# A change to a kernel

A Trainium2 kernel in raw Bass. Each change is traced through the code before it is run; then its result is given, and at the end why.

## The inputs

From the reference program:

~~~python
kernel_name = 'mk_decoder_postln_d1_seqx_r4_30d2fc'
~~~

The reference program's inputs, by name, type and shape:

~~~text
x: float32 [64, 128, 256]
ctx_1024: float32 [64, 128, 256]
L0_attn_W_q: float32 [256, 256]
L0_attn_b_q: float32 [256]
L0_attn_W_k: float32 [256, 256]
L0_attn_b_k: float32 [256]
L0_attn_W_v: float32 [256, 256]
L0_attn_b_v: float32 [256]
L0_attn_W_o: float32 [256, 256]
L0_attn_b_o: float32 [256]
L0_xattn_Wq_c: float32 [256, 256]
L0_xattn_bq_c: float32 [256]
L0_xattn_Wk_s: float32 [256, 256]
L0_xattn_bk_s: float32 [256]
L0_xattn_Wv_s: float32 [256, 256]
L0_xattn_bv_s: float32 [256]
L0_xattn_Wq_s: float32 [256, 256]
L0_xattn_bq_s: float32 [256]
L0_xattn_Wk_c: float32 [256, 256]
L0_xattn_bk_c: float32 [256]
L0_xattn_Wv_c: float32 [256, 256]
L0_xattn_bv_c: float32 [256]
L0_xattn_Wg: float32 [256, 512]
L0_xattn_bg: float32 [256]
L0_ffn_norm_weight: float32 [256]
L0_ffn_router_weight: float32 [16, 256]
L0_ffn_router_bias: float32 [16]
L0_ffn_fc1_weight: float32 [16, 1024, 256]
L0_ffn_fc1_bias: float32 [16, 1024]
L0_ffn_fc2_weight: float32 [16, 256, 1024]
L0_ffn_fc2_bias: float32 [16, 256]
~~~

## The kernel

This version passes the check below. Parts that the changes do not touch are left out, as marked.

~~~python
from contextlib import ExitStack
import concourse.bass as bass
from concourse import mybir
F32 = mybir.dt.float32
F32R = mybir.dt.float32r
BF16 = mybir.dt.bfloat16
I32 = mybir.dt.int32
ALU = mybir.AluOpType
ACT = mybir.ActivationFunctionType
AX_X = mybir.AxisListType.X
P = 128
B = 64
T = 128
D = 256
DC = D // P
H = 16
HD = D // H
N = B * T
G = 2
NG = B // G
GT = G * T
E = 16
F = 1024
FC = F // P
CAP = N // E
# ... lines 26 to 28 left out
SLOT_LO = 32
SLOT_HI = CAP // SLOT_LO
MASKED = -1e30
UNITS = 4
# ... lines 33 to 38 stand in the diff
def need(engine, semaphore, value):
    if isinstance(value, int) and value <= 0:
        return
    engine.wait_ge(semaphore, value)
def decoder_attention(nc, d, x2_dram, rows_dram, logits_dram, probs):
    with ExitStack() as ctx:
        def sb(name, shape, dt=F32):
            return ctx.enter_context(nc.sbuf_tensor(name, shape, dt))
        def sem(name):
            return ctx.enter_context(nc.semaphore(name))
# ... lines 49 to 51 left out
        wx = sb("wx", [P, 2, 2, DC, D], F32R)
        wxv = sb("wxv", [P, 2, 2, DC, VW], F32R)
# ... lines 54 to 58 left out
        values = shared[:, 4 * GT:4 * GT + G * 2 * VW].rearrange("p (g s n) -> p g s n", g=G, s=2)
        bqkv = sb("bqkv", [P, 3 * D])
        bo = sb("bo", [P, D])
        bxv = sb("bxv", [P, 2, VW])
# ... lines 63 to 66 left out
        folded_bias = sb("folded_bias", [P, 2, DC])
# ... lines 68 to 72 left out
        minus_half = sb("minus_half", [P, 1])
        eps_col = sb("eps_col", [P, 1])
# ... lines 75 to 96 left out
        stats = sb("stats", [P, 2, 6])
        mv1 = sb("mv1", [P, 2, 2])
        rstd1 = sb("rstd1", [P, 2, 1])
        x1 = sb("x1", [P, G, D])
# ... lines 101 to 109 stand in the diff
        xprobs_T = sb("xprobs_T", [P, 2, 2, T])
        mixed = sb("mixed", [P, 2, 2, D])
# ... lines 112 to 128 left out
        bank = [ctx.enter_context(nc.psum_tensor(f"bank{k}", [P, 512], F32)) for k in range(8)]
# ... lines 130 to 135 left out
        consts = sem("consts")
# ... lines 137 to 173 left out
        rstd1_ready = sem("rstd1_ready")
        x1_ready = sem("x1_ready")
# ... lines 176 to 181 stand in the diff
        fold_columns = sem("fold_columns")
        columns_high = sem("columns_high")
        columns_ready = sem("columns_ready")
        feat_done = sem("feat_done")
        feat_act = sem("feat_act")
        feat_dve = sem("feat_dve")
        xv_done = sem("xv_done")
# ... lines 189 to 195 stand in the diff
        xprobsT_done = sem("xprobsT_done")
        xprobsT_ready = sem("xprobsT_ready")
# ... lines 198 to 228 left out
        def hold_pool(pool):
            pool.tensor_tensor(pool_pad[:], eps_col[0:1, :], eps_col[0:1, :], ALU.add)
        block = ctx.enter_context(nc.Block())
# ... lines 232 to 238 stand in the diff
            for tile, src in W_PARTS:
                width = 1
                for n in tile.shape[2:]:
                    width *= n
                yield tile, src, at, width
                at += width
        W_STAGED = WCOLS - 4 * DC * D
        wx_raw = shared[:, W_STAGED:WCOLS].rearrange("p (k c n) -> p k c n", k=4, c=DC)
        def part(tile, a):
# ... lines 248 to 254 left out
        def exists(g):
            return not isinstance(g, int) or 0 <= g < NG
# ... lines 257 to 268 left out
        def _(sp):
# ... lines 270 to 298 left out
            def body(i):
# ... lines 300 to 315 left out
                if exists(i - 2):
                    for j in range(G):
                        n = G * (i - 2) + j
                        need(sp, row_ready, n + 1)
                        sp.dma_start(rows_dram[:, bass.ts(n, 1), :], row[:, j:j + 1, :]).then_inc(row_stored[j], 16)
                    need(sp, lgT_ready, i - 1)
                    sp.dma_start(logits_dram[:, bass.ts(i - 2, GT)], lgT[:]).then_inc(lgT_stored, 16)
# ... lines 323 to 328 left out
        def _(pool):
            pool.memset(minus_half[:], -0.5).then_inc(consts, 1)
            pool.memset(eps_col[:], EPS).then_inc(consts, 1)
# ... lines 332 to 336 left out
            for t in (ident, ident_bf):
                pool.affine_select(out=t[:], in_=t[:], compare_op=ALU.not_equal, fill=1.0, base=0,
                                   pattern=[[-1, P]], channel_multiplier=1).then_inc(consts, 1)
            pool.affine_select(out=mask[:], in_=mask[:], compare_op=ALU.is_ge, fill=MASKED, base=0,
# ... lines 341 to 347 stand in the diff
            def split_x(g, j):
# ... lines 349 to 351 left out
                tok = slice(j * T, (j + 1) * T)
# ... lines 353 to 357 left out
                pool.tensor_tensor(xT[:, 1, :, tok], xT_raw[:, :, tok], xT[:, 0, :, tok].bitcast(F32), ALU.subtract).then_inc(xT_ready, 1)
            def split_context(g):
# ... lines 360 to 366 left out
                pool.tensor_tensor(cT[:, 1], cT_raw[:], cT[:, 0].bitcast(F32), ALU.subtract).then_inc(cT_ready, 1)
# ... lines 368 to 394 left out
            def norm1_root(g, j):
# ... lines 396 to 400 left out
                pool.tensor_tensor(rstd1[:, j], mv1[:, j, 1:2], eps_col[:], ALU.add).then_inc(pool1, 1)
                need(pool, pool1, n + 1)
                pool.tensor_tensor(rstd1[:, j], rstd1[:, j], minus_half[:], ALU.pow).then_inc(rstd1_ready, 1)
            def norm2_roots(g, j):
# ... lines 405 to 407 left out
                var, rstd, rrms = mv2[:, j, 1:2], rstd2[:, j], rrms2[:, j]
                need(pool, xn_ready, n - 1)
                need(pool, var2_ready, n + 1)
                pool.tensor_tensor(rrms, var, eps_col[:], ALU.add).then_inc(pool2, 1)
                need(pool, pool2, 4 * n + 1)
                pool.tensor_tensor(rstd, rrms, minus_half[:], ALU.pow).then_inc(rstd2_ready, 1)
                need(pool, rstd2_ready, n + 1)
                pool.tensor_tensor(rrms, var, rstd, ALU.mult).then_inc(pool2, 1)
                need(pool, pool2, 4 * n + 2)
                pool.tensor_tensor(rrms, rrms, rstd, ALU.mult).then_inc(pool2, 1)
                need(pool, pool2, 4 * n + 3)
# ... lines 419 to 436 stand in the diff
                need(pool, x_loaded, 16 * (g + 1))
                for j in range(G):
                    pool.tensor_tensor(xb[:, j], xb[:, j], bo[:], ALU.add).then_inc(xb_ready, 1)
            def body(i):
                if isinstance(i, int) and i == 0:
# ... lines 442 to 451 left out
                add_bias(i)
# ... lines 453 to 459 stand in the diff
        @block.tensor
        def _(pe):
            pe.wait_ge(w_ready, FIRST_PARTS)
            pe.wait_ge(consts, N_FIXED)
            def split_product(out, stationary, moving, chunks):
                last = None
                for k, (a, b) in enumerate(PASSES):
# ... lines 467 to 477 left out
            def project_v(g, j):
                if not exists(g):
                    return
                tok = slice(j * T, (j + 1) * T)
                need(pe, qkT_ready, G * g + j + 1)
                split_product(bank[5][:, 0:D], lambda a, c: xT[:, a, c, tok], lambda b, c: wv[:, b, c, :], DC).then_inc(v_done, 1)
            def transpose_qk(g, j):
                if not exists(g):
# ... lines 486 to 492 stand in the diff
                    last = pe.transpose(bank[5][:, k * P:(k + 1) * P], roped[:, j, k * P:(k + 1) * P], ident[:])
# ... lines 494 to 612 left out
            def cross_values(g, j, s):
# ... lines 614 to 619 left out
                else:
                    need(pe, x1T_ready, g + 1)
                    need(pe, xv_ready, 2 * G * g + j + 1)
                split_product(bank[6 + j][:, 0:VW], lambda a, c: src[:, a, c, tok], lambda b, c: wxv[:, b, s, c, :], DC).then_inc(xv_done, 1)
            def cross_scores(g, j):
                if not exists(g):
                    return
                tok = slice(j * T, (j + 1) * T)
                if j == 0:
# ... lines 629 to 634 stand in the diff
                        last = pe.matmul(bank[6 + j][:, s * T:(s + 1) * T], feat[:, s, c, tok], keys[:, c, tok],
                                         start=(c == 0), stop=(c == DC - 1))
                last.then_inc(xscores_done, 1)
            def transpose_cross(g, j):
                if not exists(g):
                    return
                need(pe, xprobs_ready, G * g + j + 1)
# ... lines 642 to 752 left out
        def _(act):
# ... lines 754 to 758 left out
            def exponentials(g, j, t):
# ... lines 760 to 765 left out
                for h in range(HU):
                    last = act.activation(probs_a[:, t, h], bank[t % 2][:, h * T:(h + 1) * T], ACT.Exp,
                                          bias=nmax[:, UNITS * j + t, h:h + 1])
                last.then_inc(probs_ready, 1)
            def qkT_out(g, j):
# ... lines 771 to 775 left out
                act.activation(qkT[:, j, 0].rearrange("p c t -> p (c t)"), bank[5][:], ACT.Copy).then_inc(qkT_high, 1)
            def out_evacuate(g, j):
# ... lines 778 to 782 left out
                act.activation(outT[:, j].rearrange("p u t -> p (u t)"), bank[3 + j][:], ACT.Copy).then_inc(outT_ready, 1)
            def heads_out(g, j):
# ... lines 785 to 789 left out
                act.activation(headsT[:, j, 0].rearrange("p c t -> p (c t)"), bank[3 + j][:, 0:D], ACT.Copy).then_inc(headsT_high, 1)
            def x1T_out(g):
                if not exists(g):
                    return
# ... lines 794 to 809 stand in the diff
                need(act, xscores_done, G * g)
                need(act, feat_done, 2 * g + 1)
                last = None
                for m in range(DC):
                    last = act.activation(feat[:, 1, m, :], bank[6][:, m * GT:(m + 1) * GT], ACT.Identity, bias=folded_bias[:, 1, m:m + 1])
                last.then_inc(feat_act, 1)
            def cross_exponentials(g, j):
                if not exists(g):
# ... lines 818 to 827 stand in the diff
                if not exists(g):
# ... lines 829 to 832 left out
                act.activation(xprobs_T[:, j].rearrange("p s t -> p (s t)"), bank[6 + j][:, 0:2 * T], ACT.Copy).then_inc(xprobsT_ready, 1)
# ... lines 834 to 922 left out
        def _(dve):
# ... lines 924 to 949 left out
            def maxima(g, j, t):
# ... lines 951 to 955 left out
                dve.tensor_reduce(out=nmax[:, UNITS * j + t], in_=bank[t % 2][:].rearrange("p (h k) -> p h k", h=HU),
                                  axis=AX_X, op=ALU.max, negate=True).then_inc(max_ready, 1)
# ... lines 958 to 975 left out
            def heads_low(g, j):
# ... lines 977 to 979 left out
                dve.tensor_tensor(headsT[:, j, 1].rearrange("p c t -> p (c t)"), bank[3 + j][:, 0:D],
                                  headsT[:, j, 0].rearrange("p c t -> p (c t)").bitcast(F32), ALU.subtract).then_inc(headsT_ready, 1)
            def norm1_stats(g, j):
# ... lines 983 to 988 left out
                dve.tensor_tensor(pre1[:, j], bank[3 + j][:, 0:D], xb[:, j], ALU.add).then_inc(pre1_ready, 1)
                need(dve, pre1_ready, n + 1)
                dve.bn_stats(stats[:, 0], pre1[:, j]).then_inc(stats1, 1)
# ... lines 992 to 994 left out
                dve.bn_aggr(mv1[:, j], stats[:, 0]).then_inc(var1_ready, 1)
            def norm1(g, j):
# ... lines 997 to 1002 left out
                dve.tensor_scalar(x1[:, j], pre1[:, j], mv1[:, j, 0:1], rstd1[:, j], ALU.subtract, ALU.mult).then_inc(x1_ready, 1)
            def x1T_low(g):
# ... lines 1005 to 1025 stand in the diff
                need(dve, xscores_done, G * g)
                need(dve, feat_done, 2 * g + 2)
                last = None
                for m in range(DC):
                    last = dve.tensor_scalar(feat[:, 0, m, :], bank[7][:, m * GT:(m + 1) * GT], folded_bias[:, 0, m:m + 1], None, ALU.add)
                last.then_inc(feat_dve, 1)
            def values_out(g, j, s):
                if not exists(g):
# ... lines 1034 to 1050 stand in the diff
                n = G * g + j
                need(dve, mixed_ready, n - 1)
                need(dve, xprobs_ready, n + 1)
                dve.reciprocal(xrec[:, j], xsum[:, j]).then_inc(xrec_ready, 1)
            def mixedT_low(g, j):
# ... lines 1056 to 1058 left out
                dve.tensor_tensor(mixedT[:, j, 1].rearrange("p c t -> p (c t)"), bank[6 + j][:],
                                  mixedT[:, j, 0].rearrange("p c t -> p (c t)").bitcast(F32), ALU.subtract).then_inc(mixedT_ready, 1)
            def gate_out(g, j):
# ... lines 1062 to 1065 left out
                dve.tensor_tensor(gate_z[:, j], bank[6 + j][:, 0:D], bg[:], ALU.add).then_inc(gate_z_ready, 1)
            def gate_and_stats(g, j):
# ... lines 1068 to 1072 left out
                dve.scalar_tensor_tensor(diff[:, j], gate_z[:, j], 1.0, diff[:, j], ALU.add, ALU.mult).then_inc(dve_step, 1)
# ... lines 1074 to 1178 left out
def choose_tokens(nc, d, logits_dram, slots_dram, scale_dram, probs, slot_rows, used_semaphores):
    with ExitStack() as ctx:
        def sb(name, shape, dt=F32):
            return ctx.enter_context(nc.sbuf_tensor(name, shape, dt))
        def sem(name):
            return ctx.enter_context(nc.semaphore(name))
# ... lines 1185 to 1189 left out
        same_expert = sb("same_expert", [P, P])
        earlier_chunk = sb("earlier_chunk", [P, P])
# ... lines 1192 to 1198 stand in the diff
        high_neg = sb("high_neg", [P, 1], I32)
        thr_low = sb("thr_low", [P, 1], I32)
# ... lines 1201 to 1215 left out
        before = sb("before", [P, 2])
        slot = sb("slot", [P, CHUNKS, CHUNK // P, E], I32)
        digit_hi = sb("digit_hi", [P, B * E], I32)
        digit_lo = sb("digit_lo", [P, B * E], I32)
        slot_hi = sb("slot_hi", [P, B * E], BF16)
        slot_lo = sb("slot_lo", [P, B * E], BF16)
        gated = sb("gated", [P, B, E])
        gate_sum = sb("gate_sum", [P, B])
        empty = sb("empty", [P, B])
        gate_scale = sb("gate_scale", [P, B])
        KB = CHUNK // P
# ... lines 1227 to 1237 stand in the diff
        table = ctx.enter_context(nc.psum_tensor("table", [P, 512], F32))
        table2 = ctx.enter_context(nc.psum_tensor("table2", [P, 512], F32))
        keys_loaded = sem("keys_loaded")
        loaded = sem("b_loaded")
# ... lines 1242 to 1249 left out
        act_numbers = sem("act_numbers")
        pool_numbers = sem("pool_numbers")
# ... lines 1252 to 1264 stand in the diff
            sp.dma_start(keys[:], logits_dram.rearrange("e (c k) -> (e c) k", c=CHUNKS)).then_inc(keys_loaded, 16)
            sp.dma_start(same_expert[:], d["same_expert"]).then_inc(keys_loaded, 16)
            for tile, name in consts:
                sp.dma_start(tile[:], d[name]).then_inc(loaded, 16)
# ... lines 1269 to 1271 left out
            sp.wait_ge(ids_ready, 1)
            sp.dma_start(slots_dram.rearrange("e (h l) -> h e l", h=SLOT_HI), ids[:].rearrange("h (e l) -> h e l", e=E)).then_inc(lists_stored, 16)
# ... lines 1274 to 1277 left out
        def _(pe):
            pe.wait_ge(keys_loaded, 32)
            pe.wait_ge(counted, 1)
            pe.matmul(total[:, 0:3], same_expert[:], count[:], start=True, stop=True).then_inc(totalled, 1)
            with pe.Fori(0, DIGITS) as k:
                pe.wait_ge(counted, k + 2)
                pe.matmul(total[:, 0:3], signed_expert[:], count[:], start=True, stop=True).then_inc(totalled, 1)
            pe.wait_ge(loaded, 16 * len(consts))
            pe.wait_ge(counted, DIGITS + 2)
            pe.matmul(total[:, 0:1], same_expert[:], counts[:, 0:1], start=True, stop=True)
            pe.matmul(total[:, 1:2], earlier_chunk[:], counts[:, 1:2], start=True, stop=True).then_inc(totalled, 1)
            pe.wait_ge(counted, DIGITS + 3)
            pe.matmul(total[:, 0:1], earlier_chunk[:], count[:, 0:1], start=True, stop=True).then_inc(totalled, 1)
            pe.wait_ge(placed, 1)
            last = None
            for k in range(KB):
# ... lines 1294 to 1315 stand in the diff
            dve.memset(zeros[:], 0.0).then_inc(ready, 1)
            for j, pattern in enumerate((0, 1 << 30, -1 << 30)):
                dve.memset(cand[:, j:j + 1], pattern).then_inc(step, 1)
            dve.memset(weights[:], float(1 << 28)).then_inc(step, 1)
# ... lines 1320 to 1333 left out
            dve.tensor_scalar(neg[:], total[:, 0:1], float(CAP), None, ALU.is_lt).then_inc(step, 1)
            dve.tensor_scalar(neg_i[:], total[:, 0:1], float(CAP), None, ALU.is_lt).then_inc(step, 1)
            dve.tensor_scalar(high_pos[:], total[:, 1:2], float(CAP), None, ALU.is_ge).then_inc(step, 1)
            dve.tensor_scalar(high_neg[:], total[:, 2:3], float(CAP), None, ALU.is_lt).then_inc(step, 1)
# ... lines 1338 to 1397 left out
            dve.tensor_tensor_scan(place[:], ones[:], hits[:], before[:, 1:2], ALU.mult, ALU.add).then_inc(step, 1)
            dve.wait_ge(step, s + 7)
            dve.tensor_tensor(place[:], place[:], hits[:], ALU.mult).then_inc(placed, 1)
# ... lines 1401 to 1406 left out
            dve.tensor_scalar(digit_hi[:], flat, SLOT_LO.bit_length() - 1, None, ALU.arith_shift_right).then_inc(step, 1)
            dve.tensor_scalar(digit_lo[:], flat, SLOT_LO - 1, None, ALU.bitwise_and).then_inc(step, 1)
            dve.wait_ge(step, s + 10)
            dve.tensor_copy(slot_hi[:], digit_hi[:]).then_inc(step, 1)
            dve.tensor_copy(slot_lo[:], digit_lo[:]).then_inc(step, 1)
            dve.wait_ge(step, s + 12)
            def digits(quarter):
                b = quarter % 2
                columns = slice(quarter * QB * E, (quarter + 1) * QB * E)
                need(dve, act_numbers, quarter - 1)
                need(dve, pool_numbers, quarter - 1)
                last = None
                for n in range(SLOT_HI):
# ... lines 1420 to 1427 stand in the diff
            for quarter in range(QUARTERS):
                digits(quarter)
            dve.scalar_tensor_tensor(gated[:].rearrange("p b e -> p (b e)"), slot[:].rearrange("p c k e -> p (c k e)"), 0.0,
                                     probs[:].rearrange("p b e -> p (b e)"), ALU.is_ge, ALU.mult).then_inc(step, 1)
            dve.wait_ge(step, s + 13)
            dve.tensor_reduce(out=gate_sum[:], in_=gated[:], axis=AX_X, op=ALU.add).then_inc(step, 1)
# ... lines 1434 to 1436 left out
            dve.tensor_tensor(gate_sum[:], gate_sum[:], empty[:], ALU.add).then_inc(step, 1)
# ... lines 1438 to 1446 stand in the diff
            for quarter in range(QUARTERS):
# ... lines 1448 to 1457 stand in the diff
        def _(pool):
            pool.wait_ge(loaded, 16 * len(consts))
            for quarter in range(QUARTERS):
# ... lines 1461 to 1472 stand in the diff
            return ctx.enter_context(nc.sbuf_tensor(name, shape, dt))
        def sem(name):
            return ctx.enter_context(nc.semaphore(name))
# ... lines 1476 to 1493 left out
        bank = [ctx.enter_context(nc.psum_tensor(f"cbank{k}", [P, 512], F32)) for k in range(7)]
# ... lines 1495 to 1516 left out
        def loop(engine, pair):
            pair(0)
            with engine.Fori(1, E // 2) as i:
                pair(i)
# ... lines 1521 to 1664 left out
        def _(dve):
# ... lines 1666 to 1676 left out
            def pair(i):
                for k in range(2):
# ... lines 1679 to 1689 left out
                    dve.tensor_tensor(w1[:, k, 1].rearrange("p c n -> p (c n)"), w1_raw[:], w1[:, k, 0].rearrange("p c n -> p (c n)").bitcast(F32),
                                      ALU.subtract).then_inc(w1_ready, 1)
# ... lines 1692 to 1694 left out
                    for m in range(FC):
# ... lines 1696 to 1699 left out
                        dve.tensor_tensor(h[:, k, 1, m], h_full[:, m % 2], h[:, k, 0, m].bitcast(F32), ALU.subtract).then_inc(h_ready, 1)
            loop(dve, pair)
            outputs(E // 2 - 1, 1, range(QT))
def finish(nc, sum_dram, out_dram):
    with ExitStack() as ctx:
        def sb(name, shape, dt=F32):
# ... lines 1706 to 1790 stand in the diff
        slot_rows = ctx.enter_context(nc.sbuf_tensor("slot_rows", [P, E, QT], I32))
# ... lines 1792 to 1794 left out
        finish(nc, x2_dram, out_dram)
def _by_row_chunk(w):
    import numpy as np
# ... lines 1798 to 1802 left out
def _rope_tables():
# ... lines 1804 to 1807 left out
    scale = np.repeat(np.array([HD ** -0.5, 1.0], np.float32), H)
    return [np.ascontiguousarray(f(ang).astype(np.float32)[:, None, :] * scale[None, :, None]) for f in (np.cos, np.sin)]
def _layout(v):
# ... lines 1811 to 1817 left out
    a = {
# ... lines 1819 to 1838 left out
        "w2": np.stack([flat(_by_row_chunk(w.T)) for w in v["L0_ffn_fc2_weight"]]),
        "b1": np.ascontiguousarray(v["L0_ffn_fc1_bias"].reshape(E, FC, P).transpose(0, 2, 1)),
        "b2": np.ascontiguousarray(v["L0_ffn_fc2_bias"]),
    }
    expert, chunk = np.divmod(np.arange(P), CHUNKS)
    like = expert[:, None] == expert[None, :]
    a["ident"] = np.eye(P, dtype=np.float32)
    a["same_expert"] = like.astype(np.float32)
# ... lines 1847 to 1853 stand in the diff
    import concourse.bacc as bacc
    from concourse.bass_utils import run_bass_kernel_spmd as run
    arrays = _layout({name: np.asarray(a) for name, a in inputs.items()})
# ... lines 1857 to 1859 left out
    x2 = nc.dram_tensor("x2_rows", (P, B, D), F32).ap()
    rows = nc.dram_tensor("normed_rows", (P, B, ROW), F32).ap()
    logits = nc.dram_tensor("logits", (E, N), F32).ap()
    scale = nc.dram_tensor("gate_scale_rows", (P, B), F32).ap()
# ... lines 1864 to 1868 left out
~~~

## The check

Each version is built for the chip and then run in the instruction-level simulator with its race detector on. The run must end, and the outputs must be finite and agree with the reference within bounds. A version can fail by a data race, a semaphore race, a deadlock, NaN or inf, wrong values, a read of memory that it has not written, or a refusal by the build. The simulator fills memory that was never written with NaN and refuses most reads of bytes that still belong to an earlier tile. The race detector takes semaphore waits and drains, with what follows from them, as order. Queue order serves between TensorE's matmuls and transposes, except in the row-tile case below; on another engine it does not order a compute instruction's write after an earlier compute instruction's read, whatever the distance. It also counts as data races, when nothing orders them, two engines on one PSUM bank and 32-partition quadrant, reads included; two matmuls from different row tiles of one tiling mode into one bank and quadrant; and two Pool instructions in which different Q7 cores both read or both write the same 16 partitions, the cores being counted from each operand's start partition. A wait on an engine's compute instruction covers its earlier compute instructions. Most reads of SBUF or PSUM bytes last written under another tensor's name are refused, padding included.

## Change 1, to the kernel above

~~~diff
--- before.py
+++ after.py
@@ -33,6 +33,7 @@
 HU = H // UNITS
 CHUNKS = P // E
 CHUNK = N // CHUNKS
+QUAD = 4
 PASSES = ((0, 0), (0, 1), (1, 0))
 VW = D + 2
 XSCALE = float(D) ** -0.5
@@ -101,9 +102,7 @@
         x1T = sb("x1T", [P, 2, DC, GT], F32R)
         x1T_raw = sb("x1T_raw", [P, DC, GT])
         xnmax = sb("xnmax", [P, 2, 2])
-        xshift = sb("xshift", [P, 2, 2])
         xbias = sb("xbias", [P, 2, 2])
-        xscale = sb("xscale", [P, 2, 2])
         xsum = sb("xsum", [P, 2, 2])
         xrec = sb("xrec", [P, 2, 2])
         xprobs = sb("xprobs", [P, 2, 2, T])
@@ -176,6 +175,7 @@
         x1T_done = sem("x1T_done")
         x1T_high = sem("x1T_high")
         x1T_ready = sem("x1T_ready")
+        x1T_copied = sem("x1T_copied")
         folded = sem("folded")
         folded_high = sem("folded_high")
         folded_ready = sem("folded_ready")
@@ -189,7 +189,6 @@
         xv_ready = sem("xv_ready")
         xscores_done = sem("xscores_done")
         xmax_made = sem("xmax_made")
-        xshift_made = sem("xshift_made")
         xmax_ready = sem("xmax_ready")
         xprobs_ready = sem("xprobs_ready")
         xrec_ready = sem("xrec_ready")
@@ -232,7 +231,7 @@
         W_PARTS = ((wqk[:], d["wqk"]), (wv[:], d["wv"]), (wo[:], d["wo"]), (wxv[:, :, :, :, 0:D], d["wxv"]), (wg[:], d["wg"]))
         FIRST_LOADS = ((bqkv, "bqkv"), (rope_cos, "rope_cos"), (rope_sin, "rope_sin"))
         LATER_LOADS = ((bo[:], "bo"), (bxv[:, :, 0:D], "bxv"), (bg[:], "bg"), (nw[:], "nw"), (br[:], "br"), (bx[:], "bx"), (wr[:], "wr"))
-        N_FIXED = 10
+        N_FIXED = 9
         FIRST_PARTS = 2
         def weight_pieces():
             at = 0
@@ -341,7 +340,6 @@
                                pattern=[[0, HU], [-1, T]], channel_multiplier=1).then_inc(consts, 1)
             pool.memset(v_aug[:, :, :, HD:HD + 1], 1.0).then_inc(consts, 1)
             pool.memset(kblock[:].bitcast(F32), 0.0).then_inc(consts, 1)
-            pool.memset(xscale[:], XSCALE).then_inc(consts, 1)
             pool.memset(wxv[:, :, :, :, D:VW].bitcast(F32), 0.0).then_inc(consts, 1)
             pool.memset(bxv[:, :, D:VW], 0.0).then_inc(consts, 1)
             pool.wait_ge(first_loaded, 16 * len(FIRST_LOADS))
@@ -419,18 +417,6 @@
                 pool.tensor_tensor(rrms, rrms, eps_col[:], ALU.add).then_inc(pool2, 1)
                 need(pool, pool2, 4 * n + 4)
                 pool.tensor_tensor(rrms, rrms, minus_half[:], ALU.pow).then_inc(rrms_ready, 1)
-            def cross_shift(g):
-                if not exists(g):
-                    return
-                need(pool, xv_ready, 2 * G * (g + 1))
-                need(pool, xmax_made, G * (g + 1))
-                c = values[:, :, :, D:D + 1].rearrange("p g s o -> p g (s o)")
-                pool.tensor_tensor(xshift[:], xnmax[:], c, ALU.subtract).then_inc(xshift_made, 1)
-                need(pool, xshift_made, 2 * g + 1)
-                pool.tensor_tensor(xshift[:], xshift[:], c, ALU.add).then_inc(xshift_made, 1)
-                need(pool, xprobs_ready, G * g)
-                need(pool, xshift_made, 2 * g + 2)
-                pool.tensor_tensor(xbias[:], xshift[:], xscale[:], ALU.mult).then_inc(xmax_ready, 1)
             def add_bias(g):
                 if not exists(g):
                     return
@@ -453,7 +439,6 @@
                 split_x(i + 2, 0)
                 rope_products_of(i + 1, 1)
                 rope_sums(i + 1, 1)
-                cross_shift(i - 1)
                 norm1_root(i, 0)
             split_x(0, 0)
             passes(pool, body)
@@ -486,7 +471,7 @@
                     return
                 n = G * g + j
                 if j == 0:
-                    need(pe, x1T_ready, g - 1)
+                    need(pe, x1T_copied, g - 1)
                 need(pe, rope_ready, n + 1)
                 last = None
                 for k in range(2 * DC):
@@ -629,6 +614,7 @@
                     need(pe, feat_act, g + 1)
                     need(pe, feat_dve, g + 1)
                 need(pe, xv_ready, 2 * G * g + G + j + 1)
+                need(pe, x1T_copied, g + 1)
                 last = None
                 for s, keys in enumerate((cT_raw, x1T_raw)):
                     for c in range(DC):
@@ -794,16 +780,17 @@
                 need(act, xv_done, 2 * G * g)
                 need(act, xscores_done, G * g)
                 need(act, x1T_done, g + 1)
-                act.activation(x1T_raw[:].rearrange("p c (j t) -> p j c t", j=G), bank[5][:].rearrange("p (j c t) -> p j c t", j=G, c=DC), ACT.Copy)
-                act.activation(x1T[:, 0].rearrange("p c (j t) -> p j c t", j=G), bank[5][:].rearrange("p (j c t) -> p j c t", j=G, c=DC),
-                               ACT.Copy).then_inc(x1T_high, 1)
+                act.activation(x1T_raw[:].rearrange("p c (j t) -> p j c t", j=G), bank[5][:].rearrange("p (j c t) -> p j c t", j=G, c=DC),
+                               ACT.Copy).then_inc(x1T_copied, 1)
+                need(act, x1T_copied, g + 1)
+                act.activation(x1T[:, 0], x1T_raw[:], ACT.Copy).then_inc(x1T_high, 1)
             def fold_out():
                 act.wait_ge(folded, 1)
                 for s in range(2):
-                    act.activation(wx[:, 0, s].rearrange("p c n -> p (c n)"), bank[6 + s][:], ACT.Copy).then_inc(folded_high, 1)
+                    act.activation(wx[:, 0, s].rearrange("p c n -> p (c n)"), bank[6 + s][:], ACT.Copy, scale=XSCALE).then_inc(folded_high, 1)
                 act.wait_ge(fold_columns, 1)
                 act.activation(wxv[:, 0, :, :, D:D + 1].rearrange("p s c o -> p s (c o)"), bank[6][:, 4:8].rearrange("p (s c) -> p s c", s=2),
-                               ACT.Copy).then_inc(columns_high, 1)
+                               ACT.Copy, scale=XSCALE).then_inc(columns_high, 1)
             def features_out(g):
                 if not exists(g):
                     return
@@ -818,10 +805,10 @@
                     return
                 n = G * g + j
                 need(act, xprobsT_done, n - 1)
-                need(act, xmax_ready, g + 1)
+                need(act, xmax_ready, n + 1)
                 last = None
                 for s in range(2):
-                    last = act.activation(xprobs[:, j, s], bank[6 + j][:, s * T:(s + 1) * T], ACT.Exp, scale=float(D) ** -0.5,
+                    last = act.activation(xprobs[:, j, s], bank[6 + j][:, s * T:(s + 1) * T], ACT.Exp,
                                           bias=xbias[:, j, s:s + 1], accum_out=xsum[:, j, s:s + 1])
                 last.then_inc(xprobs_ready, 1)
             def cross_probs_out(g, j):
@@ -1005,21 +992,18 @@
                 if not exists(g):
                     return
                 need(dve, x1T_high, g + 1)
-                for j in range(G):
-                    last = dve.tensor_tensor(x1T[:, 1, :, j * T:(j + 1) * T], bank[5][:, j * D:(j + 1) * D].rearrange("p (c t) -> p c t", c=DC),
-                                             x1T[:, 0, :, j * T:(j + 1) * T].bitcast(F32), ALU.subtract)
-                last.then_inc(x1T_ready, 1)
+                dve.tensor_tensor(x1T[:, 1], x1T_raw[:], x1T[:, 0].bitcast(F32), ALU.subtract).then_inc(x1T_ready, 1)
             def fold_low():
                 for s in range(2):
                     dve.wait_ge(folded_high, s + 1)
-                    last = dve.tensor_tensor(wx[:, 1, s].rearrange("p c n -> p (c n)"), bank[6 + s][:],
-                                             wx[:, 0, s].rearrange("p c n -> p (c n)").bitcast(F32), ALU.subtract)
+                    last = dve.scalar_tensor_tensor(wx[:, 1, s].rearrange("p c n -> p (c n)"), bank[6 + s][:], XSCALE,
+                                                    wx[:, 0, s].rearrange("p c n -> p (c n)").bitcast(F32), ALU.mult, ALU.subtract)
                 last.then_inc(folded_ready, 1)
                 dve.wait_ge(columns_high, 1)
-                dve.tensor_copy(folded_bias[:].rearrange("p s c -> p (s c)"), bank[6][:, 0:4])
-                dve.tensor_copy(bxv[:, :, D:D + 1].rearrange("p s o -> p (s o)"), bank[6][:, 8:10]).then_inc(columns_ready, 1)
-                dve.tensor_tensor(wxv[:, 1, :, :, D:D + 1].rearrange("p s c o -> p s (c o)"), bank[6][:, 4:8].rearrange("p (s c) -> p s c", s=2),
-                                  wxv[:, 0, :, :, D:D + 1].rearrange("p s c o -> p s (c o)").bitcast(F32), ALU.subtract).then_inc(columns_ready, 1)
+                dve.tensor_scalar(folded_bias[:].rearrange("p s c -> p (s c)"), bank[6][:, 0:4], XSCALE, None, ALU.mult)
+                dve.tensor_scalar(bxv[:, :, D:D + 1].rearrange("p s o -> p (s o)"), bank[6][:, 8:10], XSCALE, None, ALU.mult).then_inc(columns_ready, 1)
+                dve.scalar_tensor_tensor(wxv[:, 1, :, :, D:D + 1].rearrange("p s c o -> p s (c o)"), bank[6][:, 4:8].rearrange("p (s c) -> p s c", s=2), XSCALE,
+                                         wxv[:, 0, :, :, D:D + 1].rearrange("p s c o -> p s (c o)").bitcast(F32), ALU.mult, ALU.subtract).then_inc(columns_ready, 1)
             def features_out(g):
                 if not exists(g):
                     return
@@ -1034,17 +1018,21 @@
                     return
                 n = G * g + j
                 need(dve, xav_done, n - 1)
-                need(dve, xmax_ready, g)
                 need(dve, xv_done, 2 * G * g + (j + 1 if s == 1 else G + j + 1))
                 dve.tensor_tensor(values[:, j, s], bank[6 + j][:, 0:VW], bxv[:, s], ALU.add).then_inc(xv_ready, 1)
             def cross_maxima(g, j):
                 if not exists(g):
                     return
                 n = G * g + j
-                need(dve, xmax_ready, g)
                 need(dve, xscores_done, n + 1)
                 dve.tensor_reduce(out=xnmax[:, j], in_=bank[6 + j][:, 0:2 * T].rearrange("p (s k) -> p s k", s=2),
                                   axis=AX_X, op=ALU.max, negate=True).then_inc(xmax_made, 1)
+                need(dve, xprobs_ready, n - 1)
+                need(dve, xmax_made, n + 1)
+                for s in range(2):
+                    c = values[:, j, s, D:D + 1]
+                    last = dve.tensor_scalar(xbias[:, j, s:s + 1], xnmax[:, j, s:s + 1], c, c, ALU.subtract, ALU.add)
+                last.then_inc(xmax_ready, 1)
             def cross_reciprocal(g, j):
                 if not exists(g):
                     return
@@ -1192,7 +1180,8 @@
         ident = sb("ident_b", [P, P])
         token_no = sb("token_no", [P, 1])
         batch_no = sb("batch_no", [P, B])
-        combine = sb("combine", [2 * SLOT_HI, SLOT_HI])
+        combine = sb("combine", [P, SLOT_HI])
+        own_expert = sb("own_expert", [P, E // QUAD, SLOT_LO, QUAD])
         zeros = sb("zeros_bf", [P, E * SLOT_LO], BF16)
         thr = sb("thr", [P, 1], I32)
         high_pos = sb("high_pos", [P, 1], I32)
@@ -1227,11 +1216,11 @@
         DIGITS = 15
         QUARTERS = 4
         QB = B // QUARTERS
-        ACT_B = QB - 4
+        ACT_B = 6
         hot_hi = sb("hot_hi", [P, 2, SLOT_HI, QB * E], BF16)
-        hot_ids = sb("hot_ids", [P, 2, 2, SLOT_HI, QB * E], BF16)
+        hot_ids = sb("hot_ids", [P, 2, QB * E // QUAD, 2, SLOT_HI, QUAD], BF16)
         hot_lo = sb("hot_lo", [P, 2, SLOT_LO, QB * E], BF16)
-        ids_two = sb("ids_two", [2 * SLOT_HI, E * SLOT_LO])
+        own_ids = sb("own_ids", [P, E // QUAD, SLOT_LO, QUAD])
         ids = sb("ids", [SLOT_HI, E * SLOT_LO], I32)
         total = ctx.enter_context(nc.psum_tensor("total", [P, 512], F32))
         placeT = ctx.enter_context(nc.psum_tensor("placeT", [P, KB, P], F32))
@@ -1252,13 +1241,13 @@
         scale_ready = sem("scale_ready")
         table_used = sem("table_used")
         table_done = sem("table_done")
-        ids_two_ready = sem("ids_two_ready")
+        own_ids_ready = sem("own_ids_ready")
         ids_done = sem("ids_done")
         ids_ready = sem("ids_ready")
         lists_stored = sem("lists_stored")
         slots_loaded = sem("slots_loaded")
         consts = ((earlier_chunk, "earlier_chunk"), (ident, "ident"),
-                  (token_no, "token_no"), (batch_no, "batch_no"), (combine, "combine"))
+                  (token_no, "token_no"), (batch_no, "batch_no"), (combine, "combine"), (own_expert, "own_expert"))
         block = ctx.enter_context(nc.Block())
         @block.sync
         def _(sp):
@@ -1294,22 +1283,22 @@
                 last = pe.transpose(placeT[:, k], place[:, k * P:(k + 1) * P], ident[:])
             last.then_inc(transposed, 1)
             pe.wait_ge(ready, 2)
-            pe.matmul(table[0:2 * SLOT_HI, :], zeros[:, 0:2 * SLOT_HI], zeros[:], start=True, stop=False)
+            pe.matmul(table[:], zeros[:, 0:P], zeros[:], start=True, stop=False)
             with pe.Fori(0, QUARTERS // 2) as i:
                 for b in range(2):
                     pe.wait_ge(lo_ready, 2 * i + b + 1)
                     pe.wait_ge(act_numbers, 2 * i + b + 1)
                     pe.wait_ge(pool_numbers, 2 * i + b + 1)
-                    for column in range(QB * E):
-                        e = column % E
-                        last = pe.matmul(table[0:2 * SLOT_HI, e * SLOT_LO:(e + 1) * SLOT_LO],
-                                         hot_ids[:, b, :, :, column:column + 1].rearrange("p two h o -> p (two h o)"),
-                                         hot_lo[:, b, :, column:column + 1].rearrange("p l o -> p (l o)"),
+                    for column in range(0, QB * E, QUAD):
+                        quad = column % E // QUAD
+                        last = pe.matmul(table[:, quad * P:(quad + 1) * P],
+                                         hot_ids[:, b, column // QUAD].rearrange("p two h e -> p (two h e)"),
+                                         hot_lo[:, b, :, column:column + QUAD],
                                          start=False, stop=False, skip_group_check=True)
                     last.then_inc(table_used, 1)
-            pe.matmul(table[0:2 * SLOT_HI, :], zeros[:, 0:2 * SLOT_HI], zeros[:], start=False, stop=True).then_inc(table_done, 1)
-            pe.wait_ge(ids_two_ready, 1)
-            pe.matmul(table2[0:SLOT_HI, :], combine[:], ids_two[:], start=True, stop=True).then_inc(ids_done, 1)
+            pe.matmul(table[:], zeros[:, 0:P], zeros[:], start=False, stop=True).then_inc(table_done, 1)
+            pe.wait_ge(own_ids_ready, 1)
+            pe.matmul(table2[0:SLOT_HI, :], combine[:], own_ids[:].rearrange("p q l e -> p (q l e)"), start=True, stop=True).then_inc(ids_done, 1)
         @block.vector
         def _(dve):
             dve.memset(ones[:], 1.0).then_inc(ready, 1)
@@ -1420,8 +1409,6 @@
                     last = dve.tensor_scalar(hot_hi[:, b, n], slot_hi[:, columns], float(n), None, ALU.is_equal)
                 last.then_inc(hi_ready, 1)
                 need(dve, table_used, quarter - 1)
-                for n in range(SLOT_HI):
-                    last = dve.tensor_scalar(hot_ids[:, b, 0, n], slot_hi[:, columns], float(n), token_no[:], ALU.is_equal, ALU.mult)
                 for n in range(SLOT_LO):
                     last = dve.tensor_scalar(hot_lo[:, b, n], slot_lo[:, columns], float(n), None, ALU.is_equal)
                 last.then_inc(lo_ready, 1)
@@ -1438,9 +1425,11 @@
             dve.wait_ge(step, s + 16)
             dve.reciprocal(gate_scale[:], gate_sum[:]).then_inc(scale_ready, 1)
             dve.wait_ge(table_done, 1)
-            dve.tensor_copy(ids_two[:], table[0:2 * SLOT_HI, :]).then_inc(ids_two_ready, 1)
+            dve.tensor_tensor(own_ids[:].rearrange("p q l e -> p (q l e)"), table[:], own_expert[:].rearrange("p q l e -> p (q l e)"),
+                              ALU.mult).then_inc(own_ids_ready, 1)
             dve.wait_ge(ids_done, 1)
-            dve.tensor_copy(ids[:], table2[0:SLOT_HI, :]).then_inc(ids_ready, 1)
+            dve.tensor_copy(ids[:].rearrange("h (q e l) -> h q e l", q=E // QUAD, e=QUAD),
+                            table2[0:SLOT_HI, :].rearrange("h (q l e) -> h q e l", q=E // QUAD, e=QUAD)).then_inc(ids_ready, 1)
         @block.scalar
         def _(act):
             act.wait_ge(loaded, 16 * len(consts))
@@ -1448,10 +1437,13 @@
                 b = quarter % 2
                 need(act, table_used, quarter - 1)
                 act.wait_ge(hi_ready, quarter + 1)
+                act.activation(hot_ids[:, b, :, 0].rearrange("p g h e -> p h g e"),
+                               hot_hi[:, b].rearrange("p h (g e) -> p h g e", e=QUAD), ACT.Copy, scale=token_no[:])
                 last = None
                 for n in range(ACT_B):
                     columns = slice(n * E, (n + 1) * E)
-                    last = act.activation(hot_ids[:, b, 1, :, columns], hot_hi[:, b, :, columns], ACT.Copy,
+                    last = act.activation(hot_ids[:, b, n * E // QUAD:(n + 1) * E // QUAD, 1].rearrange("p g h e -> p h g e"),
+                                          hot_hi[:, b, :, columns].rearrange("p h (g e) -> p h g e", e=QUAD), ACT.Copy,
                                           scale=batch_no[:, quarter * QB + n:quarter * QB + n + 1])
                 last.then_inc(act_numbers, 1)
         @block.gpsimd
@@ -1461,12 +1453,13 @@
                 b = quarter % 2
                 need(pool, table_used, quarter - 1)
                 pool.wait_ge(hi_ready, quarter + 1)
-                columns = slice(ACT_B * E, QB * E)
-                first = quarter * QB + ACT_B
-                pool.tensor_tensor(hot_ids[:, b, 1, :, columns].rearrange("p h (k e) -> p h k e", e=E),
-                                   hot_hi[:, b, :, columns].rearrange("p h (k e) -> p h k e", e=E),
-                                   batch_no[:, first:first + QB - ACT_B].unsqueeze(1).unsqueeze(3).to_broadcast([P, SLOT_HI, QB - ACT_B, E]),
-                                   ALU.mult).then_inc(pool_numbers, 1)
+                last = None
+                for n in range(ACT_B, QB):
+                    columns = slice(n * E, (n + 1) * E)
+                    last = pool.tensor_scalar(hot_ids[:, b, n * E // QUAD:(n + 1) * E // QUAD, 1].rearrange("p g h e -> p h g e"),
+                                              hot_hi[:, b, :, columns].rearrange("p h (g e) -> p h g e", e=QUAD),
+                                              batch_no[:, quarter * QB + n:quarter * QB + n + 1], None, ALU.mult)
+                last.then_inc(pool_numbers, 1)
 def run_experts(nc, d, rows_dram, scale_dram, sum_dram, slot_rows):
     with ExitStack() as ctx:
         def sb(name, shape, dt=F32):
@@ -1706,85 +1699,79 @@
             return ctx.enter_context(nc.sbuf_tensor(name, shape, dt))
         def sem(name):
             return ctx.enter_context(nc.semaphore(name))
-        S = 4
-        BUFS = 4
-        total = sb("total_d", [P, BUFS, S, D])
-        res = sb("res_d", [P, BUFS, S, D])
-        stats = sb("stats_d", [P, BUFS, S, 6])
-        mv = sb("mv_d", [P, BUFS, S, 2])
-        rstd = sb("rstd_d", [P, BUFS, S, 1])
-        eps_col = sb("eps_d", [P, S, 1])
-        minus_half = sb("minus_half_d", [P, S, 1])
+        SIZES = (2, 2, 4, 8, 8, 8, 8, 8, 8, 4, 2, 2)
+        STEPS = []
+        for size in SIZES:
+            STEPS.append((sum(SIZES[:len(STEPS)]), size))
+        total = sb("total_d", [P, B, D])
+        stats = sb("stats_d", [P, B, 6])
+        mv = sb("mv_d", [P, B, 2])
+        rstd = sb("rstd_d", [P, B, 1])
+        shift = sb("shift_d", [P, B, 1])
+        eps_col = sb("eps_d", [P, B, 1])
+        minus_half = sb("minus_half_d", [P, B, 1])
         pad = sb("pad_d", [1, 1])
-        loaded = [sem(f"d_loaded{k}") for k in range(BUFS)]
+        loaded = [sem(f"d_loaded{k}") for k in range(len(STEPS))]
         consts = sem("d_consts")
         stats_made = sem("d_stats")
         var_ready = sem("d_var")
         var_eps = sem("d_var_eps")
         rstd_ready = sem("d_rstd")
+        shift_ready = sem("d_shift")
         res_ready = sem("d_res")
-        stored = [sem(f"d_stored{k}") for k in range(BUFS)]
-        STEPS = B // S
-        def loop(engine, round_of_buffers):
-            round_of_buffers(0)
-            with engine.Fori(1, STEPS // BUFS) as i:
-                round_of_buffers(i)
+        stored = sem("d_stored")
         block = ctx.enter_context(nc.Block())
         @block.sync
         def _(sp):
-            def round_of_buffers(i):
-                for k in range(BUFS):
-                    n = BUFS * i + k
-                    need(sp, res_ready, S * (n - BUFS + 1))
-                    sp.dma_start(total[:, k], sum_dram[:, bass.ts(n, S), :]).then_inc(loaded[k], 16)
-            loop(sp, round_of_buffers)
+            for n, (at, size) in enumerate(STEPS):
+                sp.dma_start(total[:, at:at + size], sum_dram[:, at:at + size, :]).then_inc(loaded[n], 16)
         @block.gpsimd
         def _(pool):
             pool.memset(eps_col[:], EPS).then_inc(consts, 1)
             pool.memset(minus_half[:], -0.5).then_inc(consts, 1)
             pool.wait_ge(consts, 2)
-            def round_of_buffers(i):
-                for k in range(BUFS):
-                    n = BUFS * i + k
-                    need(pool, var_ready, S * (n + 1))
-                    pool.tensor_tensor(rstd[:, k], mv[:, k, :, 1:2], eps_col[:], ALU.add).then_inc(var_eps, 1)
-                    pool.wait_ge(var_eps, n + 1)
-                    pool.tensor_tensor(rstd[:, k], rstd[:, k], minus_half[:], ALU.pow).then_inc(rstd_ready, 1)
-            loop(pool, round_of_buffers)
+            for n, (at, size) in enumerate(STEPS):
+                part = slice(at, at + size)
+                need(pool, var_ready, at + size)
+                pool.tensor_tensor(rstd[:, part], mv[:, part, 1:2], eps_col[:, part], ALU.add).then_inc(var_eps, 1)
+                pool.wait_ge(var_eps, n + 1)
+                pool.tensor_tensor(rstd[:, part], rstd[:, part], minus_half[:, part], ALU.pow).then_inc(rstd_ready, 1)
         @block.scalar
         def _(act):
-            def round_of_buffers(i):
-                for k in range(BUFS):
-                    n = BUFS * i + k
-                    need(act, res_ready, S * (n + 1))
-                    act.dma_start(out_dram[:, bass.ts(n, S), :], res[:, k]).then_inc(stored[k], 16)
-            loop(act, round_of_buffers)
-            for k in range(BUFS):
-                act.wait_ge(stored[k], 16 * (STEPS // BUFS))
+            def normalise(n):
+                at, size = STEPS[n]
+                need(act, shift_ready, n + 1)
+                for b in range(at, at + size):
+                    act.activation(total[:, b], total[:, b], ACT.Identity, scale=rstd[:, b], bias=shift[:, b]).then_inc(res_ready, 1)
+            def store(n):
+                at, size = STEPS[n]
+                need(act, res_ready, at + size)
+                act.dma_start(out_dram[:, at:at + size, :], total[:, at:at + size]).then_inc(stored, 16)
+            for n in range(len(STEPS)):
+                normalise(n)
+                store(n)
+            act.wait_ge(stored, 16 * len(STEPS))
         @block.vector
         def _(dve):
-            def normalise(i, k):
-                n = BUFS * i + k
+            def moments(n):
+                at, size = STEPS[n]
+                need(dve, loaded[n], 16)
+                for b in range(at, at + size):
+                    dve.bn_stats(stats[:, b], total[:, b]).then_inc(stats_made, 1)
+                need(dve, stats_made, at + size)
+                dve.memset(pad[:], 0.0)
+                for b in range(at, at + size):
+                    dve.bn_aggr(mv[:, b], stats[:, b]).then_inc(var_ready, 1)
+            def shifts(n):
+                at, size = STEPS[n]
+                part = slice(at, at + size)
                 need(dve, rstd_ready, n + 1)
-                need(dve, stored[k], 16 * i)
-                for s in range(S):
-                    dve.tensor_scalar(res[:, k, s], total[:, k, s], mv[:, k, s, 0:1], rstd[:, k, s], ALU.subtract, ALU.mult).then_inc(res_ready, 1)
-            def round_of_buffers(i):
-                for k in range(BUFS):
-                    n = BUFS * i + k
-                    need(dve, loaded[k], 16 * (i + 1))
-                    for s in range(S):
-                        dve.bn_stats(stats[:, k, s], total[:, k, s]).then_inc(stats_made, 1)
-                    need(dve, stats_made, S * (n + 1))
-                    dve.memset(pad[:], 0.0)
-                    for s in range(S):
-                        dve.bn_aggr(mv[:, k, s], stats[:, k, s]).then_inc(var_ready, 1)
-                    if k > 0:
-                        normalise(i, k - 1)
-                    elif not isinstance(i, int):
-                        normalise(i - 1, BUFS - 1)
-            loop(dve, round_of_buffers)
-            normalise(STEPS // BUFS - 1, BUFS - 1)
+                dve.scalar_tensor_tensor(shift[:, part], mv[:, part, 0:1], -1.0, rstd[:, part], ALU.mult, ALU.mult).then_inc(shift_ready, 1)
+            for n in range(len(STEPS)):
+                moments(n)
+                if n > 0:
+                    shifts(n - 1)
+            shifts(len(STEPS) - 1)
 def decoder_layer(nc, d, x2_dram, rows_dram, logits_dram, scale_dram, slots_dram, out_dram):
     with ExitStack() as ctx:
         probs = ctx.enter_context(nc.sbuf_tensor("probs", [P, B, E], F32))
@@ -1847,7 +1834,9 @@
     a["earlier_chunk"] = (like & (chunk[:, None] < chunk[None, :])).astype(np.float32)
     a["token_no"] = np.arange(P, dtype=np.float32)[:, None]
     a["batch_no"] = _in_every_partition(np.arange(B, dtype=np.float32))
-    a["combine"] = np.concatenate([B * np.eye(SLOT_HI), np.eye(SLOT_HI)]).astype(np.float32)
+    a["combine"] = np.repeat(np.concatenate([B * np.eye(SLOT_HI), np.eye(SLOT_HI)]), QUAD, axis=0).astype(np.float32)
+    own = (np.arange(P)[:, None] % QUAD == np.arange(QUAD)[None, :]).astype(np.float32)
+    a["own_expert"] = np.ascontiguousarray(np.broadcast_to(own[:, None, None, :], (P, E // QUAD, SLOT_LO, QUAD)))
     return a
 def kernel(**inputs):
     import numpy as np
~~~

### Trace

1. The hunks in diff order:
   - QUAD=4 is added.
   - `xshift` and `xscale` go.
   - Semaphore `x1T_copied` is added and `xshift_made` removed; `N_FIXED` goes 10→9 with one memset.
   - Pool `cross_shift` and its call go.
   - `transpose_qk` waits `x1T_copied`; `cross_scores` adds that wait.
   - `x1T_out` and `x1T_low` read `x1T_raw` instead of bank 5.
   - The fold evacuations carry XSCALE.
   - `cross_exponentials` waits `xmax_ready` n+1 and loses its scale.
   - `values_out` and `cross_maxima` lose waits; the maxima now write `xbias`.
   - `choose_tokens` groups four experts per matmul: `hot_ids`, `own_ids`, `own_expert`, `combine`, 128-row `table`.
   - ACT and Pool fill `hot_ids`.
   - `finish` is rewritten with 12 steps and in-place ACT normalisation.
   - Two host arrays change.

2. `N_FIXED`: exactly one `then_inc(consts, 1)` leaves (`xscale`), so 9 matches a passing 10. No printed line still reads `xscale` or `xshift`.

3. Bank 5. Could PE overwrite it while something still reads it? The old DVE read in `x1T_low` is gone; the only reader of the transposed x1 is the ACT copy that increments `x1T_copied`. `transpose_qk(g, 0)` waits for g-1 copies, the same group number as the old `x1T_ready` wait. The second ACT instruction reads `x1T_raw` after `need(act, x1T_copied, g + 1)`, so its read-after-write is ordered. Shapes are [P,2,256] on both sides.

4. `x1T_raw` has a new DVE reader. Can ACT rewrite it for g=1 while `x1T_low(0)` reads? `x1T_out(1)` waits `xv_done` 4, all four products of group 0. `cross_values` waits `x1T_ready` g+1 = 1 in the else branch, which `x1T_low(0)` increments after its read. PE's own reads are held by `xscores_done` G*g = 2. PE's first read in `cross_scores(0)` is behind `x1T_copied` 1. Ordered both ways.

5. Scaling. XSCALE is 1/16, a power of two. `wx`, `folded_bias`, the `wxv` column D and `bxv` column D are all scaled. The low parts compute (bank*1/16) − high. Features, scores, maxima and c are then all scaled, and Exp uses no scale: algebra agrees. Each `scalar_tensor_tensor` has one PSUM input and one SBUF input, which the PSUM limit allows. DVE waits `folded_high` s+1 and `columns_high` before touching the bank ACT read, so no bank is read by both. Whether the fold column matmul waits `folded_ready` is left out; the count is unaltered.

6. `cross_maxima(n)`. Does DVE read `xnmax` before it lands? `need(dve, xmax_made, n + 1)` is there. Is c written? `xscores_done` n+1 follows PE's `xv_ready` 2Gg+G+j+1, which covers both s for this j: for n=0 it is 3, after (j0,s1), (j1,s1), (j0,s0). For `xbias`, `xprobs_ready` n-1 means unit n-2, the same j, has been read by ACT. The two `tensor_scalar` writes hit different columns and the last increments; a wait covers the earlier one. Both pointer scalars are fp32, the same dtype, as the Trainium skill's Vector page requires of a pair.

7. Write-after-read on `values` without the old `xmax_ready` wait: `values_out(n)` waits `xav_done` n-1, so unit n-2 finished its product, which follows its `xprobs_ready`, which follows ACT's `xmax_ready` wait, which follows DVE's read of c. For n=2, unit 0 is covered. `xnmax[:, j]` is rewritten only after `xscores_done` n+1, behind that same chain. Closed, though the lines linking `xav_done` to `xprobs_ready` are only partly printed (`transpose_cross` waits it).

8. Does the new wait order loop? DVE at n waits ACT at n-2; ACT at n waits DVE at n. No cycle. The removed Pool block held only its own waits; the neighbours `rope_sums` and `norm1_root` wait for their own inputs.

9. `table` layout. SLOT_HI=16, QB*E=256, 64 groups. The stationary operand is (two,h,e) = 2*16*4 = 128 columns; the moving one is [P,32,4] = 128, ordered (l,e). Column 0 goes to quad 0, column 252 to 252%16//4 = 3, columns 384..511 of the bank. Group index 252//4 = 63. Writer index n=15: 60..63. Agrees. Row p%4 = e, and `own_expert` keeps e'=e. `combine` repeats each (two,h) row four times, giving B*token + batch. The result is (q,l,e); the final copy permutes it to (q,e,l), expert 4q+e. Values up to 127 are exact in bf16.

10. Is the moving operand's 3-D shape with a 2-D output refused? Element counts both equal 128, and the output fits one bank of 512. The dims are ordinary steps (256 and 1). A refusal would rest on an unseen builder rule; a small residual risk.

11. `hot_ids` ordering. Half 0 moves from DVE to ACT: ACT waits `table_used` quarter-1 and `hi_ready` quarter+1; its last write increments `act_numbers`, covering the earlier ones. Quarters 0, 1, 3: `table_used` need −1, 0, 2. Pool writes n=6..15, ACT 0..5 of half 1: disjoint, 16 in all. `hot_hi` reuse waits both counters at quarter-1. PE waits all three. Pool's operands are SBUF only with a [P,1] fp32 scalar, all starting at partition 0.

12. The accumulation: the zero matmul with `start=True` now covers all 128 partitions × 512 columns, so every later `start=False` adds on zero. DVE reads `table` after `table_done`; `own_expert` was loaded before PE's `loaded` wait with len(consts)=6, so DVE inherits that. `own_ids` and `table2` are waited. Net growth is about 2 KiB.

13. `finish`. SIZES sum to 8+48+8 = 64; 12 steps. Step 0: loaded[0]=16, `stats_made` 2, `var_ready` 2, Pool adds and powers, `rstd_ready` 1, `shift_ready` 1, two activations, `res_ready` 2, store. Step 5: at=16, size 8, `var_ready` 24. Last: at=62, size 2, `res_ready` 64; `stored` 192. Does the in-place write clobber what `bn_stats` reads? `shift_ready` n+1 follows `rstd_ready`, `var_ready` and `stats_made` at+size, so those reads are done. `shift` = −mean*rstd, matching Identity(scale, bias). DVE's `mv` read is ordered through Pool's `var_ready` wait. `total_d` is 64 KiB of 208. `stored` is shared but awaited only in full.

14. Semaphores in `finish` rise from 14 to 20; how stages recycle or clear them is left out.

15. Weighing: no fault followed. The riskiest new access is DVE's read of `values[..., D:D+1]` with the `xmax_ready` waits removed, closed by `need(dve, xav_done, n - 1)`. Residual doubts are the operand shape of the quad matmul and the unseen semaphore recycling. The forecast is a pass.

Verdict before the run: it passes the check (chance of passing: 80 in 100).

### Result

The version passed the check. It also gave the right result on a Trainium2 chip.

## Why change 1 passed

A near version failed with a data race:

~~~text
PsumBankConflict: PSUM bank conflict (core 0): DVE READ(bank5) and the earlier Activation READ(bank5) both use PSUM bank 5, partitions 0-31, and nothing orders them: the earlier instruction is Activation instruction #70 and engine DVE is only synchronized with Activation instructions through #69.
Prior Instruction I-3412 : ACT Activation out=[dt.float32@x1T_raw_set:[[512, 128], [128, 2], [256, 2], [1, 128]]] in=[dt.float32@bank5_set:[[512, 128], [1, 512]], 0, 1, 0] func=ActivationFunctionType.Copy  update:S[x1T_copied]++1
[cut]
~~~

From that version to this one:

~~~diff
--- before.py
+++ after.py
@@ -472,5 +472,4 @@
                 n = G * g + j
                 if j == 0:
-                    need(pe, x1T_ready, g - 1)
                     need(pe, x1T_copied, g - 1)
                 need(pe, rope_ready, n + 1)
@@ -782,7 +781,8 @@
                 need(act, xscores_done, G * g)
                 need(act, x1T_done, g + 1)
-                transposed = bank[5][:].rearrange("p (j c t) -> p j c t", j=G, c=DC)
-                act.activation(x1T[:, 0].rearrange("p c (j t) -> p j c t", j=G), transposed, ACT.Copy).then_inc(x1T_high, 1)
-                act.activation(x1T_raw[:].rearrange("p c (j t) -> p j c t", j=G), transposed, ACT.Copy).then_inc(x1T_copied, 1)
+                act.activation(x1T_raw[:].rearrange("p c (j t) -> p j c t", j=G), bank[5][:].rearrange("p (j c t) -> p j c t", j=G, c=DC),
+                               ACT.Copy).then_inc(x1T_copied, 1)
+                need(act, x1T_copied, g + 1)
+                act.activation(x1T[:, 0], x1T_raw[:], ACT.Copy).then_inc(x1T_high, 1)
             def fold_out():
                 act.wait_ge(folded, 1)
@@ -993,8 +993,5 @@
                     return
                 need(dve, x1T_high, g + 1)
-                for j in range(G):
-                    last = dve.tensor_tensor(x1T[:, 1, :, j * T:(j + 1) * T], bank[5][:, j * D:(j + 1) * D].rearrange("p (c t) -> p c t", c=DC),
-                                             x1T[:, 0, :, j * T:(j + 1) * T].bitcast(F32), ALU.subtract)
-                last.then_inc(x1T_ready, 1)
+                dve.tensor_tensor(x1T[:, 1], x1T_raw[:], x1T[:, 0].bitcast(F32), ALU.subtract).then_inc(x1T_ready, 1)
             def fold_low():
                 for s in range(2):
~~~

The delicate place is PSUM bank 5, holding the transposed x1. `x1T_raw` and both halves of `x1T` derive from it. In this version one instruction reads those x1 values from the bank: the ACT copy into `x1T_raw` that increments `x1T_copied`. ACT then does `need(act, x1T_copied, g + 1)` and fills `x1T[:, 0]` from SBUF; DVE's `x1T_low` subtracts `x1T[:, 0]` from `x1T_raw`. ACT and DVE no longer meet on the bank for this value.

The near version made two ACT reads of bank 5, `x1T_high` on the first and `x1T_copied` on the second. DVE waited only for `x1T_high`, then read `bank[5]`. The message shows this: the earlier read is Activation instruction #70, writing `x1T_raw` and updating `x1T_copied`, and DVE is synchronized only through #69.

The kernel before change 1 also had DVE read the bank, but copied `x1T_raw` first and put `x1T_high` on the later copy; a wait on an engine's compute instruction covers its earlier compute instructions.

The deciding rule, two engines on one bank and quadrant, reads included, is in the check, and the Trainium skill's PSUM page reports the same as a measured hardware error. This version also gave the right result on a chip.

The trace in hindsight. Step 3 decided it: the DVE bank read is gone and the copy behind `x1T_copied` takes its place. It tested PE overwriting the bank, not ACT and DVE reading together, but the fact it found closes both.

Step 13 is false at "Step 5: at=16, size 8, `var_ready` 24". Counted from its own Step 0, the starts run 0, 2, 4, 8, 16, 24, so step 5 has at=24 and waits for 32; the quoted values belong to step 4. The conclusion stands.

Step 1 overstates that `x1T_out` reads `x1T_raw` instead of bank 5: its first copy still reads the bank, as step 3 says. Step 5's "no bank is read by both" holds only for reading at once: the printed lines have both ACT and DVE read banks 6 and 7, with DVE behind the waits.

The pass settles step 10's doubt over the operand shape and step 14's over semaphore recycling for this build. Step 5 left the fold column matmul's wait open, and step 7 leaned on partly printed lines.

To carry over. When a PSUM evacuation is split or reordered between ACT and DVE, check that the semaphore the second engine waits on covers the other engine's last read of that bank (an increment on that read or on a later compute instruction of that engine does), or that only one engine reads it.
